# A change to a kernel

A Trainium2 kernel in raw Bass. Each change is traced through the code before it is run; then its result is given, and at the end why.

## The inputs

From the reference program:

~~~python
kernel_name = 'mk_gnn_ffn_d4_gnn_r32_2f7deb'
~~~

The reference program's inputs, by name, type and shape:

~~~text
x: float32 [625, 256]
src: int32 [10000]
dst: int32 [10000]
edge_type_2: int32 [10000]
L0_gnn_W_l: float32 [256, 256]
L0_gnn_W_r: float32 [256, 256]
L0_gnn_b_r: float32 [256]
L0_ffn_ln1_w: float32 [256]
L0_ffn_ln2_w: float32 [256]
L0_ffn_wq: float32 [256, 256]
L0_ffn_wk: float32 [128, 256]
L0_ffn_wv: float32 [128, 256]
L0_ffn_wo: float32 [256, 256]
L0_ffn_router_w: float32 [8, 256]
L0_ffn_w1: float32 [8, 682, 256]
L0_ffn_w2: float32 [8, 256, 682]
L0_ffn_w3: float32 [8, 682, 256]
L1_gnn_W_rel: float32 [2, 256, 256]
L1_gnn_b_rel: float32 [2, 256]
L1_gnn_W_ih: float32 [1024, 256]
L1_gnn_b_ih: float32 [1024]
L1_gnn_b_hh: float32 [1024]
L1_gnn_W1: float32 [128, 256]
L1_gnn_b1: float32 [128]
L1_gnn_W2: float32 [128, 128]
L1_gnn_b2: float32 [128]
L1_gnn_W3: float32 [256, 128]
L1_gnn_b3: float32 [256]
L1_ffn_gamma: float32 [256]
L1_ffn_beta: float32 [256]
L1_ffn_Wr: float32 [256, 8]
L1_ffn_br: float32 [8]
L1_ffn_W1: float32 [8, 256, 512]
L1_ffn_b1: float32 [8, 512]
L1_ffn_W2: float32 [8, 512, 256]
L1_ffn_b2: float32 [8, 256]
L2_gnn_W_u: float32 [8, 256]
L2_gnn_b_u: float32 [8]
L2_gnn_W_v: float32 [8, 256]
L2_ffn_router_w: float32 [8, 256]
L2_ffn_w1: float32 [8, 256, 256]
L2_ffn_b1: float32 [8, 256]
L2_ffn_w2: float32 [8, 256, 256]
L2_ffn_b2: float32 [8, 256]
L3_gnn_dWl1: float32 [3, 256, 256]
L3_gnn_dWr1: float32 [3, 256, 256]
L3_gnn_db1: float32 [3, 256]
L3_gnn_dWl2: float32 [3, 256, 256]
L3_gnn_dWr2: float32 [3, 256, 256]
L3_gnn_db2: float32 [3, 256]
L3_gnn_pool_w: float32 [3, 256]
L3_gnn_uWl1: float32 [2, 256, 256]
L3_gnn_uWr1: float32 [2, 256, 256]
L3_gnn_ub1: float32 [2, 256]
L3_gnn_uWl2: float32 [2, 256, 256]
L3_gnn_uWr2: float32 [2, 256, 256]
L3_gnn_ub2: float32 [2, 256]
L3_ffn_W1: float32 [256, 1024]
L3_ffn_b1: float32 [1024]
L3_ffn_Wg: float32 [1024, 8]
L3_ffn_bg: float32 [8]
L3_ffn_Wd: float32 [8, 1024, 256]
L3_ffn_bd: float32 [8, 256]
~~~

## The kernel

This version passes the check below. Parts that the changes do not touch are left out, as marked.

~~~python
from contextlib import ExitStack
import numpy as np
import concourse.bass as bass
from concourse import mybir
F32 = mybir.dt.float32
BF16 = mybir.dt.bfloat16
F16 = mybir.dt.float16
I32 = mybir.dt.int32
ALU = mybir.AluOpType
ACT = mybir.ActivationFunctionType
AX = mybir.AxisListType
N = 625
D = 256
E = 10000
TP = 125
NT = N // TP
KD = D // 128
# ... lines 18 to 24 left out
ET = E // TP
GE = 4
NG = ET // GE
HALVES = ((0, 375), (375, 250))
HALF_TILES = ((0, 3), (3, 5))
LEVELS = (625, 313, 157, 79)
SLOTS = 128
# ... lines 32 to 54 left out
def tiles(n):
    return [(t, t * TP, min(TP, n - t * TP)) for t in range(-(-n // TP))]
class Fields:
    def __init__(self, *fields):
        self.at, self.size = {}, 0
# ... lines 60 to 65 left out
CONST = Fields(("ident", 128), ("ones", 128), ("iota", 626), ("cos", NT * 64), ("sin", NT * 64),
               ("causal", TP), ("before", TP), ("before8", 64), ("groups", 2 * NG), ("cummean", 3 * 313))
ROWS = Fields(("l0_b_r", D), ("l1_b_rel", 2 * D), ("l1_b3", D))
ROWS3 = Fields(*[(f"l3_db{k}_{i}", D) for i in range(3) for k in (1, 2)],
              *[(f"l3_ub{k}_{i}", D) for i in range(2) for k in (1, 2)])
COLS = Fields(("ln1_w", KD), ("ln2_w", KD), ("b_rel", 2 * KD), ("b_ih", 6), ("b_hh", 6), ("g_b1", 1), ("g_b2", 1),
              ("gamma", KD), ("beta", KD), ("l3_b1", 8), ("b_u", 1), ("l1_br", 1), ("l3_bg", 1))
W0 = Fields(("wl", KD * D), ("wr", KD * D), ("wqkv", KD * 512), ("wo", KD * D), ("router", KD * NX))
W1 = Fields(("w_rel", 2 * KD * D), ("w_ih", KD * 768), ("w1", KD * 128), ("w2", 128), ("w3", D))
WR = Fields(("l1", KD * NX), ("l2", KD * NX), ("l3", 8 * NX), ("wu", KD * NX), ("wv", KD * NX))
WG = Fields(*[(f"d{m}{k}_{i}", KD * D) for i in range(3) for k in (1, 2) for m in "lr"],
            *[(f"u{m}{k}_{i}", KD * D) for i in range(2) for k in (1, 2) for m in "lr"])
SLOT0 = KD * (2 * FULL0 + TAIL0) + M0 * D
def build(nc, io, out):
    with ExitStack() as ctx:
        def sb(name, shape, dt=F32):
            return ctx.enter_context(nc.sbuf_tensor(name, shape, dt))
        def sem(name):
            return ctx.enter_context(nc.semaphore(name))
        const = sb("const", [128, CONST.size])
        rows = sb("rows", [128, ROWS.size])
        cols = sb("cols", [128, COLS.size])
        w0 = sb("w0", [128, max(W0.size, KD * 1024)])
        w1 = sb("w1", [128, W1.size])
        rows3 = w1[:, 0:ROWS3.size]
        wr = sb("wr", [128, WR.size])
        b2s = sb("b2s", [NX, 3 * D])
        poolw = sb("poolw", [128, 3 * D])
        X = sb("X", [TP, NT, D])
        XN = sb("XN", [TP, NT, D])
        XWE = sb("XWE", [TP, NT, D + 1])
        ROOT = sb("ROOT", [TP, NT, D])
        XT = sb("XT", [128, KD, N])
        ST = sb("ST", [128, KD, N])
        AT = sb("AT", [TP, NT, N])
        MB = sb("MB", [128, NT * N])
        arena = sb("arena", [128, max(2 * NT * N, WG.size)])
        ring = sb("ring", [128, 2, SLOT0])
        HT = sb("HT", [128, 8 * N])
        col = sb("col", [TP, 256])
        gate = sb("gate", [TP, 6, NT, NX])
        comb = sb("comb", [TP, NT, NX])
        combT = sb("combT", [NX, N])
        silu = sb("silu", [128, 2, 375])
# ... lines 110 to 116 stand in the diff
            sem(x) for x in ("power_set", "cell_in", "tanh_in", "tanh_in_read", "tanh_out"))
        A0T = arena[0:TP, 0:NT * N].rearrange("p (t n) -> p t n", t=NT)
        A1T = arena[0:TP, NT * N:2 * NT * N].rearrange("p (t n) -> p t n", t=NT)
        AR = (A0T, A1T)
        PS = ctx.enter_context(nc.psum_tensor("PS", [128, 8, 512], F32))
        PF = PS[:, :, :].rearrange("p b n -> p (b n)")
        ident = CONST(const, "ident")
# ... lines 124 to 131 stand in the diff
        dve_full, dve_free = sem("dve_full"), sem("dve_free")
# ... lines 133 to 145 stand in the diff
        hid_full, hid_free, y_full, y_used = ({L: sem(f"{x}{L}") for L in (2,)}
                                              for x in ("hid_full", "hid_free", "y_full", "y_used"))
        silu_ready = sem("silu_ready")
# ... lines 149 to 170 left out
        rows_in, x_biased, skip_biased = sem("rows_in"), sem("x_biased"), sem("skip_biased")
# ... lines 172 to 175 left out
        def view(tensor, at, parts, *shape):
            size = int(np.prod(shape))
            v = tensor[0:parts, at:at + size]
            if len(shape) == 2:
                v = v.rearrange("p (a b) -> p a b", a=shape[0])
            if len(shape) == 3:
                v = v.rearrange("p (a b c) -> p a b c", a=shape[0], b=shape[1])
# ... lines 183 to 195 stand in the diff
        qk = view(MB, 0, TP, NT, 384)
        vv = view(MB, NT * 384, TP, NT, 128)
        rope = view(ROOT[:, :, :].rearrange("p t n -> p (t n)"), 0, TP, 2, 384)
        ahead_mask = scratch[:, 0:N]
        msg = (XWE, ROOT)
        lstm = view(HT, 0, 128, 6, N)
        XH = view(HT, 0, TP, NT, NX * 33)
        larger = view(HT, NT * NX * 33, TP, 2, N)
# ... lines 204 to 213 left out
        shift = [view(col, 200 + 16 * j, TP, 2, NT) for j in range(2)]
# ... lines 215 to 217 left out
        XL = {1: view(MB, 0, TP, 3, D), 2: view(MB, 768, TP, 2, D), 3: view(MB, 1280, TP, 1, D)}
# ... lines 219 to 222 left out
        ADJ = {1: view(HT, 2 * NT * 313, TP, 3, 313), 2: view(HT, (2 * NT + 3) * 313, TP, 2, 157)}
# ... lines 224 to 306 left out
        def _(pe):
# ... lines 308 to 313 left out
            def dve_bank():
                if n["v"] >= 4:
                    pe.wait_ge(dve_free, n["v"] - 3)
                n["v"] += 1
                return 4 + (n["v"] - 1) % 4
            def emptied():
                pe.wait_ge(act_free, n["a"])
                pe.wait_ge(dve_free, n["v"])
# ... lines 322 to 324 left out
            def transposes(src, rows_=N, wait=True, busy=0):
                ts = tiles(rows_)
                for part in (ts[:4], ts[4:]):
# ... lines 328 to 332 left out
                    for t, c0, c in part:
                        if wait:
                            n["xn"] += 1
                            pe.wait_ge(xn_ready, n["xn"])
                        mm = [pe.transpose(PS[:, banks[k], c0 - part[0][1]:c0 - part[0][1] + c],
                                           src[0:c, t, k * 128:(k + 1) * 128], ident[0:c, 0:c]) for k in range(KD)]
                    mm[0].then_inc(dve_full, 1)
                    mm[1].then_inc(act_full, 1)
            def root_tile(bank, src_t, wr_, c0, c):
                for k in range(KD):
# ... lines 343 to 354 stand in the diff
                                       start=(s == 0), stop=(s == len(ts) - 1))
                    mm.then_inc(dve_full, 1)
            def sage(src_t, adj, wl, wr_, rows_):
                for t, c0, c in tiles(rows_):
                    root_tile(act_bank(), src_t, wl, c0, c).then_inc(act_full, 1)
                for t, c0, c in tiles(rows_):
                    root_tile(dve_bank(), src_t, wr_, c0, c).then_inc(dve_full, 1)
                sage_sums(adj, rows_)
            def logits(src_t, w, kk):
# ... lines 364 to 368 left out
                mm.then_inc(dve_full, 1)
# ... lines 370 to 381 left out
            def bias2(which):
                pe.wait_ge(comb_ready, which)
                for part in (range(4), range(4, 5)):
# ... lines 385 to 388 left out
                    mm.then_inc(act_full, 1)
                pe.wait_ge(act_free, n["a"])
                if which == 2:
                    pe.wait_ge(y_used[2], 5 + NX * NT)
                for t in range(NT):
                    bank = dve_bank()
                    pe.matmul(PS[0:TP, bank, 0:D], combT[:, t * TP:(t + 1) * TP], b2s[:, (which - 1) * D:which * D],
                              start=True, stop=True).then_inc(dve_full, 1)
            def y_out(L, i, b, hid, w2, blocks, h_tiles):
                for t in h_tiles:
                    if t % 2 == 0:
                        pe.wait_ge(y_used[L], i * 10 + (5 * b + min(t + 2, NT)))
                    for k in range(blocks):
                        mm = pe.matmul(PS[0:TP, 5 + t // 2, (t % 2) * D:(t % 2 + 1) * D],
                                       hid[:, k, t * TP:(t + 1) * TP], w2[:, k, :],
# ... lines 404 to 460 stand in the diff
                wqkv = wv(w0, W0, "wqkv", KD)
                for t, c0, c in tiles(N):
                    bank = dve_bank()
                    for k in range(KD):
                        mm = pe.matmul(PS[0:c, bank, :], XT[:, k, c0:c0 + c], wqkv[:, k, :],
                                       start=(k == 0), stop=(k == KD - 1))
                    mm.then_inc(dve_full, 1)
                for t, c0, c in tiles(N):
# ... lines 469 to 475 left out
                    mm.then_inc(dve_full, 1)
# ... lines 477 to 490 left out
                def turn(s):
# ... lines 492 to 496 left out
                    for kb in range(t + 1):
                        bank, at = (4 + j, kb * 128) if kb < 4 else (7, j * 128)
# ... lines 499 to 900 left out
            def layer3_moe():
# ... lines 902 to 949 left out
                    down(i)
                pe.wait_ge(ys_taken[3], BLOCKS[3])
# ... lines 952 to 958 stand in the diff
            layer1_moe()
            layer2_gnn()
# ... lines 961 to 964 left out
        def _(dve):
            n = {"v": 0, "chain": 0, "norm": 0}
            def link(ins):
                n["chain"] += 1
                ins.then_inc(chain, 1)
                dve.wait_ge(chain, n["chain"])
            def taken(ins):
                ins.then_inc(dve_free, 1)
            def bank():
                n["v"] += 1
                dve.wait_ge(dve_full, n["v"])
                return 4 + (n["v"] - 1) % 4
            def own_banks():
                dve.wait_ge(dve_free, n["v"])
            def rstd(power_base):
                n["norm"] += 1
                power_base.then_inc(var_ready, 1)
                dve.wait_ge(rstd_ready, n["norm"])
            def turned(pt):
                return PF[0:TP, pt * 512:pt * 512 + NT * 128].rearrange("p (k n) -> p k n", k=NT)[:, :, 0:TP]
            stats = col[:, 32:32 + NT * 6].rearrange("p (t s) -> p t s", t=NT)
# ... lines 986 to 994 left out
            def layer_norm(src, dst, signal, measured=False, times=1.0, plus=1e-5):
# ... lines 996 to 1031 left out
            def take_transposes(dst, rows_=N, scale=None, bias=None):
                ts = tiles(rows_)
                for part in (ts[:4], ts[4:]):
                    if not part:
                        continue
                    c0, c1 = part[0][1], part[-1][1] + part[-1][2]
                    b = bank()
                    if scale is None:
                        taken(dve.tensor_copy(dst[:, 0, c0:c1], PS[:, b, 0:c1 - c0]))
                    elif bias is None:
                        taken(dve.tensor_scalar(dst[:, 0, c0:c1], PS[:, b, 0:c1 - c0], scale[:, 0:1], None, ALU.mult))
                    else:
                        taken(dve.tensor_scalar(dst[:, 0, c0:c1], PS[:, b, 0:c1 - c0], scale[:, 0:1], bias[:, 0:1],
                                                ALU.mult, ALU.add))
            def take_projected(rows_):
                for t, c0, c in tiles(rows_):
                    b = bank()
                    taken(dve.tensor_copy(XWE[0:c, t, 0:D], PS[0:c, b, 0:D]))
# ... lines 1050 to 1055 left out
            def sage(rows_, level, first, finish):
                ts = tiles(rows_)
                rd = 80 + 8 * level
                for t, c0, c in ts:
                    b = bank()
                    if first:
                        link(dve.tensor_scalar(col[0:c, 120 + t:121 + t], PS[0:c, b, D:D + 1], 1.0, None, ALU.max))
                        link(dve.reciprocal(col[0:c, rd + t:rd + t + 1], col[0:c, 120 + t:121 + t]))
                    ins = dve.scalar_tensor_tensor(ROOT[0:c, t, :], PS[0:c, b, 0:D], col[0:c, rd + t:rd + t + 1],
                                                   ROOT[0:c, t, :], ALU.mult, ALU.add)
                    taken(ins)
                    own_banks()
                    finish(t, c)
# ... lines 1069 to 1074 left out
            def chained():
                dve.wait_ge(chain, n["chain"])
# ... lines 1077 to 1249 left out
            def experts(L):
                with dve.Fori(0, NX // 2) as i:
                    for b in range(2):
                        add_expert(L, i, b, range(NT))
# ... lines 1254 to 1341 stand in the diff
                layer_and_rms_norm()
                take_transposes(XT, scale=COLS(cols, "ln1_w"))
                cos = CONST(const, "cos", TP).rearrange("p (t n) -> p t n", t=NT)
                sin = CONST(const, "sin", TP).rearrange("p (t n) -> p t n", t=NT)
                for t in range(NT):
                    b = bank()
                    src = PS[0:TP, b, 0:384].rearrange("p (h n) -> p h n", h=6)
# ... lines 1349 to 1510 left out
                def shifts(h, t0, t1):
                    j = h % 2
                    link(dve.scalar_tensor_tensor(bent[j][:, t0:t1], umax[j][:, t0:t1], -0.2, v08[:, t0:t1, h],
                                                  ALU.mult, ALU.add))
                    link(dve.scalar_tensor_tensor(shift[j][:, 0, t0:t1], umax[j][:, t0:t1], -1.0, bent[j][:, t0:t1],
                                                  ALU.mult, ALU.min))
                    dve.tensor_tensor(shift[j][:, 1, t0:t1], shift[j][:, 0, t0:t1], v08[:, t0:t1, h],
                                      ALU.subtract).then_inc(shift_ready, 1)
# ... lines 1519 to 1640 left out
                        dve.tensor_scalar(PT[0:c, t, 0:kept], CONST(const, "iota", TP)[0:c, 0:kept], own, None,
                                          ALU.is_equal).then_inc(perm_ready, 1)
# ... lines 1643 to 1668 left out
            def layer3_moe():
# ... lines 1670 to 1686 left out
                for t in range(NT):
                    b = bank()
                    taken(dve.tensor_tensor(X[:, t, :], X[:, t, :], PS[0:TP, b, 0:D], ALU.add))
                own_banks()
                mix_rows(3)
            def own_norm():
# ... lines 1693 to 1699 stand in the diff
            layer1_moe()
            layer2_gnn()
# ... lines 1702 to 1705 left out
        def _(act):
# ... lines 1707 to 1709 left out
            def bank():
                n["a"] += 1
                act.wait_ge(act_full, n["a"])
                return (n["a"] - 1) % 4
            def take_transposes(dst, rows_=N, scale=None, bias=None):
                ts = tiles(rows_)
                for part in (ts[:4], ts[4:]):
                    if not part:
                        continue
                    c0, c1 = part[0][1], part[-1][1] + part[-1][2]
                    b = bank()
                    act.activation(dst[:, 1, c0:c1], PS[:, b, 0:c1 - c0], ACT.Identity,
                                   scale=1.0 if scale is None else scale[:, 1:2],
                                   bias=0.0 if bias is None else bias[:, 1:2]).then_inc(act_free, 1)
            def take_projected(rows_):
                for t, c0, c in tiles(rows_):
                    b = bank()
                    act.activation(XWE[0:c, t, 0:D], PS[0:c, b, 0:D], ACT.Copy).then_inc(act_free, 1)
            def feature_major(m_blocks, func, dst, bias):
                for m in range(m_blocks):
                    for c0, c in HALVES:
                        b = bank()
                        act.activation(dst(m)[:, c0:c0 + c], PS[:, b, 0:c], func, bias=bias(m)).then_inc(act_free, 1)
            def take_logits(name):
                for c0, c in HALVES:
                    b = bank()
                    act.activation(combT[:, c0:c0 + c], PS[0:NX, b, 0:c], ACT.Identity,
                                   bias=COLS(cols, name, NX)).then_inc(act_free, 1)
            def gating(L):
# ... lines 1739 to 1753 stand in the diff
                rsum = col[:, 164:166]
                rinv = col[:, 166:168]
                def weigh(s):
# ... lines 1757 to 1761 left out
                    act.activation(probs[:, j, 0:keys], PF[0:TP, j * 1024:j * 1024 + keys], ACT.Exp,
                                   bias=nmx[:, j:j + 1], scale=0.125, accum_out=rsum[:, j:j + 1]).then_inc(probs_ready, 1)
                def normalise(s):
# ... lines 1765 to 1767 left out
                    act.activation(probs[:, j, 0:keys], probs[:, j, 0:keys], ACT.Identity,
                                   scale=rinv[:, j:j + 1]).then_inc(scaled_ready, 1)
# ... lines 1770 to 1943 left out
            def layer3_moe():
# ... lines 1945 to 1957 left out
                for i in range(BLOCKS[3]):
# ... lines 1959 to 1961 left out
                    act.activation(xs[3][i % 2][:, 0:4, :], PS[:, 2 * (i % 2), :].rearrange("p (m n) -> p m n", m=4),
                                   ACT.Copy).then_inc(left_taken, 1)
                turn_comb()
            edges()
            act.wait_ge(small_in, 16 * 5)
# ... lines 1967 to 1975 left out
        def _(pool):
            pool.memset(power[:, :], -0.5).then_inc(power_set, 1)
            pool.wait_ge(power_set, 1)
            def rstd(j):
                pool.wait_ge(var_ready, j + 1)
                pool.tensor_tensor(col[:, 8:8 + NT], col[:, 0:NT], power[:, :], ALU.pow).then_inc(rstd_ready, 1)
            def bias_to_x(bias, normed):
# ... lines 1983 to 1990 stand in the diff
            pool.iota(number_i[:, 1:1 + MOST], [[SLOTS, MOST]], base=2 * N + 2 * NT,
# ... lines 1992 to 1997 stand in the diff
                               ALU.pow).then_inc(rstd_ready, 1)
            rstd(2)
# ... lines 2000 to 2028 left out
            pool.wait_ge(small_in, 16 * 5)
            pool.memset(wuv, 0.0).then_inc(wuv_ready, 1)
            pool.wait_ge(wuv_ready, 1)
            for at, name in ((0, "wu"), (32, "wv")):
                pool.tensor_copy(wuv[:, :, at:at + NX], wv(wr, WR, name, KD)).then_inc(wuv_ready, 1)
            for j in range(5, 9):
                rstd(j)
            pool.wait_ge(gnn3_in, 96)
            bias_to_x(ROWS3(rows3, "l3_ub2_0", TP), 8 * NT)
            for i in range(2):
                pool.wait_ge(perm_ready, pooled_tiles[i])
                for t, c0, c in tiles(LEVELS[i]):
                    pool.wait_ge(skip_ready, NT * i + t + 1)
                    pool.tensor_tensor(SKIP[i][0:c, t, :], SKIP[i][0:c, t, :],
                                       ROWS3(rows3, f"l3_ub1_{i}", TP)[0:c, :], ALU.add).then_inc(skip_biased, 1)
            rstd(9)
# ... lines 2045 to 2057 stand in the diff
            br = COLS.at["l1_br"][0]
            sp.dma_start(route[:, 304:304 + NX], io["cols"][0:NX, br:br + 1].rearrange("e o -> o e").broadcast_to([128, NX]),
                         allow_slow_non_contiguous=True).then_inc(router_in, 16)
            sp.dma_start(poolw[:, :], io["poolw"].broadcast_to([128, 3 * D])).then_inc(small_in, 16)
            def gnn3_part(j):
                part = WG.size // 5
                if j < 5:
                    sp.dma_start(arena[:, j * part:(j + 1) * part],
                                 io["gnn3"][:, j * part:(j + 1) * part]).then_inc(gnn3_in, 16)
                else:
                    sp.dma_start(rows3, io["rows3"].broadcast_to([128, ROWS3.size])).then_inc(gnn3_in, 16)
            def experts(L, size):
# ... lines 2070 to 2075 left out
                sp.wait_ge(act_free, hidden_turned["uv"])
# ... lines 2077 to 2186 left out
    put("iota", np.tile(np.arange(626), (128, 1)))
# ... lines 2188 to 2199 left out
    put("groups", np.tile(np.concatenate([NG - g, g + 1]), (128, 1)))
# ... lines 2201 to 2259 left out
    arrays, io = {}, {}
    for name, v in host.items():
        arrays[f"in_{name}"] = np.ascontiguousarray(v)
        io[name] = nc.dram_tensor(f"in_{name}", v.shape, mybir.dt.from_np(v.dtype), kind="ExternalInput").ap()
# ... lines 2264 to 2266 left out
~~~

## The check

Each version is built for the chip and then run in the instruction-level simulator with its race detector on. The run must end, and the outputs must be finite and agree with the reference within bounds. A version can fail by a data race, a semaphore race, a deadlock, NaN or inf, wrong values, a read of memory that it has not written, or a refusal by the build. The simulator fills memory that was never written with NaN and refuses most reads of bytes that still belong to an earlier tile.

## Change 1, to the kernel above

~~~diff
--- before.py
+++ after.py
@@ -110,7 +110,11 @@
         zeros = sb("zeros", [1, 512], BF16)
         bsum = sb("bsum", [128, 6])
         ranges = sb("ranges", [1, 3 * NT], I32)
-        inside_ready, ranges_ready = sem("inside_ready"), sem("ranges_ready")
+        inside_ready, counted, ranges_ready = sem("inside_ready"), sem("counted"), sem("ranges_ready")
+        patterns_out, patterns_ready, groups_in, tables_in = (
+            sem(x) for x in ("patterns_out", "patterns_ready", "groups_in", "tables_in"))
+        src_in, dst_in, means_ready, var_taken, root_added = (
+            sem(x) for x in ("src_in", "dst_in", "means_ready", "var_taken", "root_added"))
         power = sb("power", [TP, NT])
         scratch = sb("scratch", [TP, 2 * NT * NX * NX])
         power_set, cell_in, tanh_in, tanh_in_read, tanh_out = (
@@ -124,8 +128,8 @@
         ones = CONST(const, "ones")
         def wv(tensor, fields, name, k):
             return fields(tensor, name).rearrange("p (k n) -> p k n", k=k)
-        const_in, w0_in, x_in, edges_in, small_in, gnn3_in, w1_3_in = (
-            sem(n) for n in ("const_in", "w0_in", "x_in", "edges_in", "small_in", "gnn3_in", "w1_3_in"))
+        const_in, w0_in, x_in, type_in, small_in, gnn3_in, w1_3_in = (
+            sem(n) for n in ("const_in", "w0_in", "x_in", "type_in", "small_in", "gnn3_in", "w1_3_in"))
         slot_in = [sem(f"slot_in{b}") for b in range(2)]
         out_done = sem("out_done")
         act_full, act_free = sem("act_full"), sem("act_free")
@@ -133,13 +137,12 @@
         chain = sem("chain")
         onehots, edge_mm = sem("onehots"), sem("edge_mm")
         adj_full, adj_copied, adj_copied_act = sem("adj_full"), sem("adj_copied"), sem("adj_copied_act")
+        assert GE * NG == ET
         var_ready, rstd_ready = sem("var_ready"), sem("rstd_ready")
         xn_ready = sem("xn_ready")
         gnn_weights_used = sem("gnn_weights_used")
         layer_done = sem("layer_done")
         zeros_ready, at_ready, rope_ready = sem("zeros_ready"), sem("at_ready"), sem("rope_ready")
-        root_full = sem("root_full")
-        root_ready = sem("root_ready")
         scores_full, nmax_ready, probs_ready = sem("scores_full"), sem("nmax_ready"), sem("probs_ready")
         pt_full, pt_copied, y_out_full, y_taken = (sem(x) for x in ("pt_full", "pt_copied", "y_out_full", "y_taken"))
         logit_ready, exp_ready, comb_ready = sem("logit_ready"), sem("exp_ready"), sem("comb_ready")
@@ -183,13 +186,20 @@
             return v
         gate64 = view(scratch, 0, TP, 2, NT, NX * NX)
         nodes = view(MB, 0, TP, 3 * ET).bitcast(I32).rearrange("p (a e) -> p a e", a=3)
-        nodef = view(MB, 3 * ET, TP, 3, ET)
+        srcf = view(MB, 3 * ET, TP, ET)
+        keyf = view(MB, 4 * ET, TP, ET)
+        dstf = view(MB, 5 * ET, TP, ET)
         iota16 = view(MB, 6 * ET, TP, 313).bitcast(F16)
+        target16 = view(MB, 6 * ET + 313, TP, NT * TP).bitcast(F16).rearrange("p (d c) -> p d c", d=NT)
         src_hot = HT[0:TP, 0:GE * 313].bitcast(BF16).rearrange("p (q n) -> p q n", q=GE)
         dst_hot = HT[0:TP, GE * 313:GE * (313 + TP)].bitcast(BF16).rearrange("p (q n) -> p q n", q=GE)
-        inside = view(HT, 2000, TP, NT, ET)
-        local = view(HT, 2400, TP, NT, ET)
-        work = HT[0:1, 2800:2800 + 3 * NT * NG + 4 * NT]
+        inside = HT[0:TP, 1760:1760 + NT * ET // 2].bitcast(BF16).rearrange("p (d e) -> p d e", d=NT)
+        inside_flat = inside.rearrange("p d e -> p (d e)")
+        above = HT[0:TP, 1960:1960 + (NT + 1) * ET // 2].bitcast(BF16).rearrange("p (d e) -> p d e", d=NT + 1)
+        numbers = view(HT, 2200, TP, 626 + 2 * NT * TP).bitcast(I32)
+        sums = view(HT, 2200, TP, NT - 1, D + 1)
+        work = HT[0:1, 4100:4100 + 3 * NT * NG + 4 * NT]
+        AB = arena[0:TP, 0:2 * NT * N].rearrange("p (r t n) -> p r t n", r=2, t=NT)
         qkT = view(HT, 0, 128, 3, N)
         probs = view(HT, 3 * N, TP, 2, N)
         pT = [view(HT, 5 * N, TP, NT, 2 * TP), view(ST[:, :, :].rearrange("p k n -> p (k n)"), 0, TP, NT, 2 * TP)]
@@ -343,12 +353,10 @@
                     mm = pe.matmul(PS[0:c, bank, 0:D], src_t[:, k, c0:c0 + c], wr_[:, k, :],
                                    start=(k == 0), stop=(k == KD - 1))
                 return mm
-            def sage_sums(adj, rows_, adj_tiles=False):
+            def sage_sums(adj, rows_):
                 ts = tiles(rows_)
                 emptied()
                 for t, c0, c in ts:
-                    if adj_tiles:
-                        pe.wait_ge(at_ready, t + 1)
                     bank = dve_bank()
                     for s, s0, sc in ts:
                         mm = pe.matmul(PS[0:c, bank, 0:D + 1], adj[0:sc, s, c0:c0 + c], XWE[0:sc, s, :],
@@ -404,57 +412,84 @@
                                        start=(k == 0), stop=(k == blocks - 1))
                     mm.then_inc(y_full[L], 1)
             def edges():
-                pe.wait_ge(const_in, 16)
-                pe.wait_ge(inside_ready, NT)
-                for d in range(NT):
-                    mm = pe.matmul(PS[0:1, 7, d * ET:(d + 1) * ET], ones[0:TP, 0:1], inside[:, d, :],
-                                   start=True, stop=True)
-                mm.then_inc(dve_full, 4)
-                n["v"] = 4
-                transposes(XN)
-                pe.wait_ge(w0_in, 16)
-                emptied()
-                for t, c0, c in tiles(N):
-                    root_tile(dve_bank(), XT, wv(w0, W0, "wl", KD), c0, c).then_inc(dve_full, 1)
-                emptied()
-                pe.wait_ge(ranges_ready, 1)
-                for d in range(NT):
+                pe.wait_ge(inside_ready, 2)
+                mm = pe.matmul(PS[0:1, 7, 0:NT * ET], above[:, 0, 0:1], inside_flat, start=True, stop=True)
+                mm.then_inc(dve_full, 7)
+                n["v"] = 7
+                for _ in range(24):
+                    pe.matmul(PS[0:TP, 6, 0:2 * TP], inside_flat[:, 0:TP], inside_flat[:, 0:2 * TP], start=True, stop=True)
+                wl, wr_ = wv(w0, W0, "wl", KD), wv(w0, W0, "wr", KD)
+                def side_bank():
+                    if n["a"] >= 2:
+                        pe.wait_ge(act_free, n["a"] - 1)
+                    n["a"] += 1
+                    return 7 - (n["a"] - 1) % 2
+                def turn_nodes(ts):
+                    for k in range(KD):
+                        bank = side_bank()
+                        for t in ts:
+                            pe.wait_ge(xn_ready, t + 1)
+                            mm = pe.transpose(PS[:, bank, (t - ts[0]) * TP:(t - ts[0] + 1) * TP],
+                                              XN[:, t, k * 128:(k + 1) * 128], ident[0:TP, 0:TP])
+                        mm.then_inc(act_full, 1)
+                def sum_tile(t, bank):
+                    pe.wait_ge(at_ready, t + 1)
+                    pe.wait_ge(act_free, 9)
+                    for s in range(NT):
+                        mm = pe.matmul(PS[0:TP, bank, 0:D + 1], AT[:, s, t * TP:(t + 1) * TP], XWE[:, s, :],
+                                       start=(s == 0), stop=(s == NT - 1))
+                    return mm
+                def beside(d):
+                    if d == 0:
+                        pe.wait_ge(const_in, 16)
+                        turn_nodes(range(4))
+                        turn_nodes(range(4, 5))
+                        n["xn"] = NT
+                    if d == 1:
+                        pe.wait_ge(w0_in, 16)
+                        pe.wait_ge(act_free, n["a"])
+                        for t in range(NT):
+                            root_tile(side_bank(), XT, wl, t * TP, TP).then_inc(act_full, 1)
+                    if d == 2:
+                        for t in range(NT):
+                            root_tile(side_bank(), XT, wr_, t * TP, TP).then_inc(act_full, 1)
+                    for t in {2: (0, 1), 3: (2,), 4: (3,)}.get(d, ()):
+                        sum_tile(t, side_bank()).then_inc(act_full, 1)
+                    if d == 4:
+                        sum_tile(4, dve_bank()).then_inc(dve_full, 1)
+                def limits(d):
+                    if d == 1:
+                        pe.wait_ge(ranges_ready, 2)
                     start = pe.value_load(ranges[0:1, d:d + 1], min_val=0, max_val=NG - 1)
                     stop = pe.value_load(ranges[0:1, NT + d:NT + d + 1], min_val=1, max_val=NG)
-                    shift = pe.value_load(ranges[0:1, 2 * NT + d:2 * NT + d + 1], min_val=0, max_val=NT * NG)
-                    if d:
-                        pe.wait_ge(adj_copied, d)
-                        pe.wait_ge(adj_copied_act, d)
-                    else:
+                    if d == 0:
+                        return start, stop, NG - start
+                    return start, stop, pe.value_load(ranges[0:1, 2 * NT + d:2 * NT + d + 1], min_val=0, max_val=NT * NG)
+                pe.wait_ge(ranges_ready, 1)
+                start, stop, shift = limits(0)
+                for d in range(NT):
+                    base = 3 * (d % 2)
+                    if d >= 2:
+                        pe.wait_ge(adj_copied_act, d - 1)
+                    if d == 0:
                         pe.wait_ge(zeros_ready, 1)
-                    for m in range(NT):
-                        pe.matmul(PS[0:TP, m, 0:2 * TP], zeros[:, 0:TP], zeros[:, 0:2 * TP], start=True, stop=False)
+                    for b, c in ((0, 4 * TP), (1, 4 * TP), (2, 2 * TP)):
+                        pe.matmul(PS[0:TP, base + b, 0:c], zeros[:, 0:TP], zeros[:, 0:c], start=True, stop=False)
                     with pe.Fori(start, stop) as i:
                         for q in range(GE):
                             pe.wait_ge(onehots, shift * GE + i * GE + (q + 1))
                             for m in range(NT):
-                                mm = pe.matmul(PS[0:TP, m, 0:2 * TP], src_hot[:, q, m * TP:(m + 1) * TP],
-                                               dst_hot[:, q, :], start=False, stop=False)
+                                mm = pe.matmul(PS[0:TP, base + m // 2, m % 2 * 2 * TP:(m % 2 + 1) * 2 * TP],
+                                               src_hot[:, q, m * TP:(m + 1) * TP], dst_hot[:, q, :],
+                                               start=False, stop=False)
                             mm.then_inc(edge_mm, 1)
-                    for m in range(NT):
-                        mm = pe.matmul(PS[0:TP, m, 0:2 * TP], zeros[:, 0:TP], zeros[:, 0:2 * TP],
-                                       start=False, stop=True)
+                    for b, c in ((0, 4 * TP), (1, 4 * TP), (2, 2 * TP)):
+                        mm = pe.matmul(PS[0:TP, base + b, 0:c], zeros[:, 0:TP], zeros[:, 0:c], start=False, stop=True)
                     mm.then_inc(adj_full, 1)
-                    if d >= 3:
-                        pe.wait_ge(root_ready, d - 2)
-                    for k in range(KD):
-                        pe.matmul(PS[0:TP, 5 + d % 3, 0:D], XT[:, k, d * TP:(d + 1) * TP],
-                                  wv(w0, W0, "wr", KD)[:, k, :], start=(k == 0), stop=False)
-                    if d == 0:
-                        pe.wait_ge(rows_in, 16)
-                    pe.matmul(PS[0:TP, 5 + d % 3, 0:D], ones[0:1, 0:TP], ROWS(rows, "l0_b_r", 1),
-                              start=False, stop=True).then_inc(root_full, 1)
-                pe.wait_ge(root_ready, NT)
-                pe.wait_ge(adj_copied, NT)
-                pe.wait_ge(adj_copied_act, NT)
-            def layer0_gnn():
-                pe.wait_ge(small_in, 16 * 5)
-                sage_sums(AT, N, adj_tiles=True)
+                    if d + 1 < NT:
+                        start, stop, shift = limits(d + 1)
+                    beside(d)
+                pe.wait_ge(act_free, n["a"])
             def layer0_attention():
                 transposes(ROOT, busy=18)
                 emptied()
@@ -952,7 +987,7 @@
                 bias2(3)
             pe.sem_inc(edge_mm, GE * NG + GE)
             edges()
-            layer0_gnn()
+            pe.wait_ge(small_in, 16 * 5)
             layer0_attention()
             layer0_moe()
             layer1_gnn()
@@ -1254,88 +1289,111 @@
                 dve.wait_ge(y_used[L], 5 + NX * NT)
             def edges():
                 dve.sem_inc(onehots, GE * NG)
+                n["norm"] = 1
                 dve.memset(zeros[:, :], 0.0).then_inc(zeros_ready, 1)
-                dve.wait_ge(x_in, 16)
-                layer_norm(X, XN, True)
-                dve.wait_ge(const_in, 16)
-                dve.tensor_copy(iota16, CONST(const, "iota", TP))
+                dve.memset(above[:, 0, :], 1.0).then_inc(inside_ready, 1)
+                dve.memset(above[:, NT, :], 0.0)
                 dve.memset(XWE[:, :, D:D + 1], 1.0)
                 dve.memset(no_edge, -NEG)
-                dve.wait_ge(edges_in, 48)
-                link(dve.tensor_copy(nodef, nodes))
-                for d in range(NT):
-                    ins = dve.tensor_scalar(local[:, d, :], nodef[:, 1, :], -float(d * TP), None, ALU.add)
+                dve.wait_ge(patterns_out, 2)
+                dve.tensor_copy(iota16, numbers[:, 0:626]).then_inc(patterns_ready, 1)
+                dve.tensor_copy(target16.rearrange("p d c -> p (d c)"), numbers[:, 626:626 + 2 * NT * TP]
+                                ).then_inc(patterns_ready, 1)
+                dve.wait_ge(dst_in, 32)
+                link(dve.tensor_copy(dstf, nodes[:, 1, :]))
+                for d in range(1, NT):
+                    ins = dve.tensor_scalar(above[:, d, :], dstf, float(d * TP), None, ALU.is_ge)
                 link(ins)
-                for d in range(NT):
-                    ins = dve.tensor_scalar(scratch[:, d * ET:(d + 1) * ET], local[:, d, :], 0.0, None, ALU.is_ge)
-                link(ins)
-                for d in range(NT):
-                    dve.scalar_tensor_tensor(inside[:, d, :], local[:, d, :], float(TP),
-                                             scratch[:, d * ET:(d + 1) * ET], ALU.is_lt,
-                                             ALU.mult).then_inc(inside_ready, 1)
-                dve.wait_ge(inside_ready, NT)
-                for d in range(NT):
-                    ins = dve.scalar_tensor_tensor(local[:, d, :], nodef[:, 2, :], float(TP), local[:, d, :],
-                                                   ALU.mult, ALU.add)
-                link(ins)
-                for d in range(NT):
-                    ins = dve.scalar_tensor_tensor(local[:, d, :], local[:, d, :], 1.0, inside[:, d, :],
-                                                   ALU.add, ALU.mult)
-                link(ins)
-                link(dve.tensor_scalar(local, local, -1.0, None, ALU.add))
-                dve.wait_ge(dve_full, 4)
-                n["v"] = 4
+                dve.tensor_tensor(inside, above[:, 0:NT, :], above[:, 1:NT + 1, :], ALU.subtract).then_inc(inside_ready, 1)
+                dve.wait_ge(groups_in, 16)
+                dve.wait_ge(dve_full, 7)
+                n["v"] = 7
                 found = work[:, 0:NT * NG].rearrange("p (d g) -> p d g", d=NT)
-                first, last = (work[:, (1 + j) * NT * NG:(2 + j) * NT * NG].rearrange("p (d g) -> p d g", d=NT)
-                               for j in range(2))
+                ends = work[:, NT * NG:3 * NT * NG].rearrange("p (a d g) -> p a d g", a=2, d=NT)
                 lim = work[:, 3 * NT * NG:3 * NT * NG + 4 * NT].rearrange("p (a d) -> p a d", a=4)
                 dve.tensor_reduce(found, PS[0:1, 7, 0:NT * ET].rearrange("p (d g q) -> p d g q", d=NT, q=GE), AX.X,
-                                  ALU.add).then_inc(dve_free, 4)
-                dve.wait_ge(dve_free, 4)
-                take_transposes(XT)
-                link(dve.tensor_scalar(found, found, 0.0, None, ALU.is_gt))
+                                  ALU.add).then_inc(dve_free, 7)
+                dve.wait_ge(dve_free, 7)
                 weights = CONST(const, "groups", 1).rearrange("p (a g) -> p a g", a=2)
-                for j, v in enumerate((first, last)):
-                    link(dve.tensor_tensor(v, found, weights[:, j:j + 1, :].broadcast_to([1, NT, NG]), ALU.mult))
-                    link(dve.tensor_reduce(lim[:, j, :], v, AX.X, ALU.max))
-                link(dve.tensor_scalar(lim[:, 0, :], lim[:, 0, :], 1.0, None, ALU.max))
-                link(dve.tensor_scalar(lim[:, 0, :], lim[:, 0, :], -1.0, float(NG), ALU.mult, ALU.add))
-                link(dve.tensor_scalar(lim[:, 3, :], lim[:, 0, :], 1.0, None, ALU.add))
-                link(dve.tensor_tensor(lim[:, 1, :], lim[:, 1, :], lim[:, 3, :], ALU.max))
-                link(dve.tensor_tensor(lim[:, 3, :], lim[:, 1, :], lim[:, 0, :], ALU.subtract))
-                link(dve.memset(lim[:, 2, :], float(NG)))
-                for d in range(1, NT):
-                    link(dve.tensor_tensor(lim[:, 2, d:d + 1], lim[:, 2, d - 1:d], lim[:, 3, d - 1:d], ALU.add))
-                link(dve.tensor_tensor(lim[:, 2, :], lim[:, 2, :], lim[:, 0, :], ALU.subtract))
-                dve.tensor_copy(ranges[:, :], lim[:, 0:3, :].rearrange("p a d -> p (a d)")).then_inc(ranges_ready, 1)
-                take_projected(N)
+                for a in range(2):
+                    ins = dve.scalar_tensor_tensor(ends[:, a], found, 0.0, weights[:, a:a + 1, :].broadcast_to([1, NT, NG]),
+                                                   ALU.is_gt, ALU.mult)
+                link(ins)
+                link(dve.tensor_reduce(lim[:, 0:2, :], ends, AX.X, ALU.max))
+                link(dve.tensor_scalar(lim[:, 0, :], lim[:, 0, :], 1.0, -1.0, ALU.max, ALU.mult))
+                link(dve.tensor_scalar(lim[:, 0, :], lim[:, 0, :], float(NG), None, ALU.add))
+                link(dve.scalar_tensor_tensor(lim[:, 1, :], lim[:, 0, :], 1.0, lim[:, 1, :], ALU.add, ALU.max))
+                dve.tensor_copy(ranges[:, 0:2 * NT], lim[:, 0:2, :].rearrange("p a d -> p (a d)")).then_inc(ranges_ready, 1)
+                dve.wait_ge(src_in, 32)
+                dve.tensor_copy(srcf, nodes[:, 0, :]).then_inc(chain, 1)
+                dve.wait_ge(type_in, 32)
+                dve.tensor_copy(keyf, nodes[:, 2, :]).then_inc(chain, 1)
+                n["chain"] += 2
+                chained()
+                link(dve.scalar_tensor_tensor(keyf, keyf, float(N), dstf, ALU.mult, ALU.add))
+                dve.wait_ge(patterns_ready, 2)
                 dve.wait_ge(ranges_ready, 1)
-                for d in range(NT):
+                def limits(d):
+                    if d == 1:
+                        dve.wait_ge(ranges_ready, 2)
                     start = dve.value_load(ranges[0:1, d:d + 1], min_val=0, max_val=NG - 1)
                     stop = dve.value_load(ranges[0:1, NT + d:NT + d + 1], min_val=1, max_val=NG)
-                    shift = dve.value_load(ranges[0:1, 2 * NT + d:2 * NT + d + 1], min_val=0, max_val=NT * NG)
+                    if d == 0:
+                        return start, stop, NG - start
+                    return start, stop, dve.value_load(ranges[0:1, 2 * NT + d:2 * NT + d + 1], min_val=0, max_val=NT * NG)
+                def shifts():
+                    link(dve.tensor_tensor(lim[:, 3, :], lim[:, 1, :], lim[:, 0, :], ALU.subtract))
+                    link(dve.memset(lim[:, 2, :], float(NG)))
+                    for d in range(1, NT):
+                        link(dve.tensor_tensor(lim[:, 2, d:d + 1], lim[:, 2, d - 1:d], lim[:, 3, d - 1:d], ALU.add))
+                    link(dve.tensor_tensor(lim[:, 2, :], lim[:, 2, :], lim[:, 0, :], ALU.subtract))
+                    dve.tensor_copy(ranges[:, 2 * NT:3 * NT], lim[:, 2, :]).then_inc(ranges_ready, 1)
+                def both_types(d):
+                    cut = slice(d * TP, (d + 1) * TP)
+                    dve.wait_ge(adj_copied_act, d + 1)
+                    dve.tensor_tensor(AT[:, :, cut], A0T[:, :, cut], A1T[:, :, cut], ALU.add).then_inc(at_ready, 1)
+                def finish(t, of):
+                    link(dve.tensor_scalar(col[0:TP, 120 + t:121 + t], of[:, D:D + 1], 1.0, None, ALU.max))
+                    link(dve.reciprocal(col[0:TP, 80 + t:81 + t], col[0:TP, 120 + t:121 + t]))
+                    dve.wait_ge(root_added, t + 2)
+                    ins = dve.scalar_tensor_tensor(X[:, t, :], of[:, 0:D], col[0:TP, 80 + t:81 + t], X[:, t, :],
+                                                   ALU.mult, ALU.add)
+                    link(ins)
+                    ins = dve.bn_stats(stats[:, t, :], X[:, t, :])
+                    return ins
+                def finish_taken(t):
+                    dve.wait_ge(act_free, 15 + t)
+                    return finish(t, sums[:, t, :])
+                start, stop, shift = limits(0)
+                for d in range(NT):
                     with dve.Fori(start, stop) as i:
                         for q in range(GE):
                             j = bass.ds(i * GE + q, 1)
                             dve.wait_ge(edge_mm, shift * GE + i * GE + (q + 1))
-                            dve.tensor_scalar(src_hot[:, q, :], iota16, nodef[:, 0, j], None, ALU.is_equal)
-                            dve.tensor_scalar(dst_hot[:, q, :], iota16[:, 0:2 * TP], local[:, d, j], None,
+                            dve.tensor_scalar(src_hot[:, q, :], iota16, srcf[:, j], None, ALU.is_equal)
+                            dve.tensor_scalar(dst_hot[:, q, :], target16[:, d, :], keyf[:, j], None,
                                               ALU.is_equal).then_inc(onehots, 1)
-                    dve.wait_ge(adj_full, d + 1)
-                    for r in range(2):
-                        ins = dve.tensor_copy(AR[r][:, 3:NT, d * TP:(d + 1) * TP], PS[0:TP, 3:NT, r * TP:(r + 1) * TP])
-                    ins.then_inc(adj_copied, 1)
-                dve.wait_ge(adj_copied, NT)
-                dve.wait_ge(adj_copied_act, NT)
-                for d in range(NT):
-                    cut = slice(d * TP, (d + 1) * TP)
-                    dve.tensor_tensor(AT[:, :, cut], A0T[:, :, cut], A1T[:, :, cut], ALU.add).then_inc(at_ready, 1)
-            def layer0_gnn():
-                dve.wait_ge(at_ready, NT)
-                dve.wait_ge(root_ready, NT)
-                sage(N, 0, True, add_to_x)
-                chained()
-                link(dve.bn_stats(stats[:, NT - 1, :], X[:, NT - 1, :]))
+                    if d == 0:
+                        shifts()
+                    if d + 1 < NT:
+                        start, stop, shift = limits(d + 1)
+                    if d:
+                        both_types(d - 1)
+                    for t in {3: (0,), 4: (1, 2)}.get(d, ()):
+                        finish_taken(t)
+                dve.wait_ge(adj_full, NT)
+                cut = slice((NT - 1) * TP, N)
+                dve.tensor_copy(AB[:, :, 2:4, cut], PS[0:TP, 1, 0:4 * TP].rearrange("p (m r c) -> p r m c", m=2, r=2))
+                dve.tensor_copy(AB[:, :, 4, cut], PS[0:TP, 2, 0:2 * TP].rearrange("p (r c) -> p r c", r=2)
+                                ).then_inc(adj_copied, 1)
+                dve.wait_ge(adj_copied, 1)
+                both_types(NT - 1)
+                finish_taken(NT - 2)
+                b = bank()
+                dve.wait_ge(act_free, 18)
+                ins = finish(NT - 1, PS[0:TP, b, 0:D + 1])
+                taken(ins)
+                own_banks()
             def layer0_attention():
                 dve.memset(ahead_mask[:, 0:N - TP], 0.0)
                 dve.tensor_copy(ahead_mask[:, N - TP:N], CONST(const, "causal", TP))
@@ -1693,7 +1751,7 @@
                 link(dve.tensor_copy(col[:, 16:17], col[:, 0:1]))
             edges()
             dve.wait_ge(small_in, 16 * 5)
-            layer0_gnn()
+            dve.wait_ge(tables_in, 32)
             layer0_attention()
             layer0_moe()
             layer1_gnn()
@@ -1739,15 +1797,54 @@
                 act.wait_ge(logit_ready, L + 1)
                 act.activation(gate[:, 1], gate[:, 1], ACT.Exp).then_inc(exp_ready, 1)
             def edges():
-                take_transposes(XT)
-                for d in range(NT):
+                total, neg_mean, squares, shift = (col[:, a:a + NT] for a in (24, 32, 40, 48))
+                act.wait_ge(x_in, 32)
+                for t in range(NT):
+                    ins = act.activation(XN[:, t, :], X[:, t, :], ACT.Copy, accum_out=total[:, t:t + 1])
+                ins.then_inc(means_ready, 1)
+                act.wait_ge(means_ready, 1)
+                act.activation(neg_mean, total, ACT.Copy, scale=-1.0 / D).then_inc(means_ready, 1)
+                act.wait_ge(means_ready, 2)
+                for t in range(NT):
+                    ins = act.activation(XN[:, t, :], X[:, t, :], ACT.Square, bias=neg_mean[:, t:t + 1],
+                                         accum_out=squares[:, t:t + 1])
+                ins.then_inc(var_ready, 1)
+                act.wait_ge(rstd_ready, 1)
+                for t in range(NT):
+                    act.activation(XN[:, t, :], X[:, t, :], ACT.Identity, scale=col[:, 8 + t:9 + t],
+                                   bias=shift[:, t:t + 1]).then_inc(xn_ready, 1)
+                def take(dst, src):
+                    b = n["a"]
+                    n["a"] += 1
+                    act.wait_ge(act_full, n["a"])
+                    act.activation(dst, PS[0:dst.shape[0], 7 - b % 2, 0:src], ACT.Copy).then_inc(act_free, 1)
+                def adjacency(d):
+                    cut = slice(d * TP, (d + 1) * TP)
+                    base = 3 * (d % 2)
                     act.wait_ge(adj_full, d + 1)
-                    for r in range(2):
-                        ins = act.activation(AR[r][:, 0:3, d * TP:(d + 1) * TP], PS[0:TP, 0:3, r * TP:(r + 1) * TP],
+                    for b in range(2 if d < NT - 1 else 1):
+                        ins = act.activation(AB[:, :, 2 * b:2 * b + 2, cut],
+                                             PS[0:TP, base + b, 0:4 * TP].rearrange("p (m r c) -> p r m c", m=2, r=2),
+                                             ACT.Copy)
+                    if d < NT - 1:
+                        ins = act.activation(AB[:, :, 4, cut], PS[0:TP, base + 2, 0:2 * TP].rearrange("p (r c) -> p r c", r=2),
                                              ACT.Copy)
                     ins.then_inc(adj_copied_act, 1)
-                    act.wait_ge(root_full, d + 1)
-                    act.activation(ROOT[:, d, :], PS[0:TP, 5 + d % 3, 0:D], ACT.Copy).then_inc(root_ready, 1)
+                for d in range(NT):
+                    adjacency(d)
+                    if d == 0:
+                        for k in range(KD):
+                            take(XT[:, k, 0:4 * TP], 4 * TP)
+                        for k in range(KD):
+                            take(XT[:, k, 4 * TP:N], TP)
+                    if d == 1:
+                        for t in range(NT):
+                            take(XWE[:, t, 0:D], D)
+                    if d == 2:
+                        for t in range(NT):
+                            take(ROOT[:, t, :], D)
+                    for t in {2: (0, 1), 3: (2,), 4: (3,)}.get(d, ()):
+                        take(sums[:, t, :], D + 1)
             def layer0_attention():
                 take_transposes(XT, scale=COLS(cols, "ln1_w"))
                 nmx = col[:, 162:164]
@@ -1983,8 +2080,18 @@
                 pool.wait_ge(xn_ready, normed)
                 pool.tensor_tensor(X[:, :, :], X[:, :, :], bias.unsqueeze(1).broadcast_to([TP, NT, D]),
                                    ALU.add).then_inc(x_biased, 1)
-            rstd(0)
+            pool.iota(numbers[:, 0:626], [[1, 626]], base=0, channel_multiplier=0).then_inc(patterns_out, 1)
+            pool.iota(numbers[:, 626:626 + 2 * NT * TP].rearrange("p (d r c) -> p d r c", d=NT, r=2),
+                      [[TP, NT], [N, 2], [1, TP]], base=0, channel_multiplier=0).then_inc(patterns_out, 1)
+            neg_mean, squares, shift = (col[:, a:a + NT] for a in (32, 40, 48))
+            pool.wait_ge(var_ready, 1)
+            pool.tensor_scalar(col[:, 0:NT], squares, 1.0 / D, 1e-5, ALU.mult, ALU.add).then_inc(var_taken, 1)
+            pool.wait_ge(var_taken, 1)
+            pool.tensor_tensor(col[:, 8:8 + NT], col[:, 0:NT], power[:, :], ALU.pow).then_inc(var_taken, 1)
+            pool.wait_ge(var_taken, 2)
+            pool.tensor_tensor(shift, neg_mean, col[:, 8:8 + NT], ALU.mult).then_inc(rstd_ready, 1)
             pool.wait_ge(const_in, 16)
+            pool.wait_ge(tables_in, 32)
             pool.tensor_tensor(upper, CONST(const, "before", TP), ident[0:TP, 0:TP], ALU.add).then_inc(pattern_ready, 1)
             pool.tensor_copy(ones16, ones[0:TP, 0:TP]).then_inc(pattern_ready, 1)
             pool.iota(number_i[:, 0:1], [[0, 1]], base=1, channel_multiplier=1).then_inc(numbered, 1)
@@ -1992,6 +2099,14 @@
                       channel_multiplier=1).then_inc(numbered, 1)
             pool.wait_ge(numbered, 2)
             pool.tensor_copy(number, number_i).then_inc(pattern_ready, 1)
+            pool.wait_ge(rows_in, 16)
+            pool.wait_ge(xn_ready, NT)
+            pool.tensor_tensor(X[:, :, :], X[:, :, :], ROWS(rows, "l0_b_r", TP).unsqueeze(1).broadcast_to([TP, NT, D]),
+                               ALU.add).then_inc(root_added, 1)
+            pool.wait_ge(root_added, 1)
+            for t in range(NT):
+                pool.wait_ge(act_free, 10 + t)
+                pool.tensor_tensor(X[:, t, :], X[:, t, :], ROOT[:, t, :], ALU.add).then_inc(root_added, 1)
             pool.wait_ge(var_ready, 2)
             two = col[:, 0:208].rearrange("p (a n) -> p a n", a=2)
             pool.tensor_tensor(two[:, :, 8:8 + NT], two[:, :, 0:NT], power[:, :].unsqueeze(1).broadcast_to([TP, 2, NT]),
@@ -2045,13 +2160,22 @@
             exchange(3)
         @block.sync
         def _(sp):
-            sp.dma_start(X[:, :, :], io["x"]).then_inc(x_in, 16)
-            sp.dma_start(nodes[:, 0, :], io["src"]).then_inc(edges_in, 16)
-            sp.dma_start(nodes[:, 1, :], io["dst"]).then_inc(edges_in, 16)
-            sp.dma_start(nodes[:, 2, :], io["etype"]).then_inc(edges_in, 16)
-            sp.dma_start(const[:, :], io["const"]).then_inc(const_in, 16)
+            def in_rows(dst, src, signal):
+                for p0, p1 in ((0, 120), (120, TP)):
+                    sp.dma_start(dst[p0:p1], src[p0:p1]).then_inc(signal, 16)
+            in_rows(nodes[:, 1, :], io["dst"], dst_in)
+            g0 = CONST.at["groups"][0]
+            g1 = g0 + 2 * NG
+            sp.dma_start(const[0:1, g0:g1], io["const"][0:1, g0:g1]).then_inc(groups_in, 16)
+            in_rows(X, io["x"], x_in)
+            in_rows(nodes[:, 0, :], io["src"], src_in)
+            in_rows(nodes[:, 2, :], io["etype"], type_in)
+            c0, c1 = CONST.at["iota"][0], CONST.at["cos"][0]
+            sp.dma_start(const[:, 0:c0], io["const"][:, 0:c0]).then_inc(const_in, 16)
             sp.dma_start(w0[:, 0:W0.size], io["w0"]).then_inc(w0_in, 16)
             sp.dma_start(rows[:, :], io["rows"].broadcast_to([128, ROWS.size])).then_inc(rows_in, 16)
+            for a, b in ((c1, g0), (g1, CONST.size)):
+                sp.dma_start(const[:, a:b], io["const"][:, a:b]).then_inc(tables_in, 16)
             for dst, name in ((cols[:, :], "cols"), (w1[:, :], "w1"),
                               (wr[:, :], "wr"), (b2s[:, :], "b2s")):
                 sp.dma_start(dst, io[name]).then_inc(small_in, 16)
~~~

### Trace

1. Hunks in order.
- Semaphores: `counted`, `patterns_*`, `groups_in`, `tables_in`, `src_in`, `dst_in`, `means_ready`, `var_taken`, `root_added`, `type_in` are added. `edges_in`, `root_full`, `root_ready` are removed.
- Views: `srcf`, `keyf`, `dstf`, `target16` in MB; `inside`, `above`, `numbers`, `sums`, `work` in HT; `AB` over arena.
- PE: `sage_sums` loses `adj_tiles`. `edges()` is rewritten over bank sets 0–2, 3–5 and side banks 7 and 6. `layer0_gnn` is folded in.
- DVE: new masks, limits, one-hots and finish of layer 0.
- ACT: first layer norm, adjacency copies, takes from the side banks.
- Pool: two iotas into `numbers`, first rstd, bias and root added to X.
- SP: row-split loads. `const` is no longer loaded whole but by column ranges.

2. Do the HT and MB views overlap? ET=80, NG=20, GE=4. HT: `src_hot` 0–1252, `dst_hot` 1252–1752, `inside` 1760–1960, `above` 1960–2200, `numbers` 2200–4076, `work` 4100–4420, all under 5000. `sums` 2200–3228 lies on `numbers`. The first `take(sums...)` follows PE's `sum_tile`, which follows `at_ready`, which DVE raises after its `wait_ge(patterns_ready, 2)`, so both reads of `numbers` have finished. MB: `nodes` 0–240, the float rows 240–480, `iota16` 480–793, `target16` 793–1418, under 3125. Disjoint where it matters.

3. Do the one-hot targets match? Pool's pattern `[[TP, NT], [N, 2], [1, TP]]` gives 125d + 625r + c. The key is `etype*625 + dst`, at most 1249, exact in fp16. Column r*125+c of `dst_hot` is therefore type r, node 125d+c. PE places block m at bank base+m//2, offset m%2*250, and ACT's rearrange `(m r c)` reads it so. Correct.

4. Are the adjacency banks reused safely? d=0 uses 0–2, d=1 uses 3–5, d=2 returns to 0–2 after `pe.wait_ge(adj_copied_act, 1)`. d=4 waits for 3, so the copies of d=2 are done. At d=4 ACT copies bank 0 and DVE copies banks 1 and 2, different banks. `both_types(4)` needs `adj_copied` 1 and `adj_copied_act` 5. Ordered.

5. Do the side-bank counts agree? PE raises `act_full` 4 times for the transposes, 5 for wl (9), 5 for wr (14), 2 at d=2 (16), one each at d=3 (17) and d=4 (18). ACT takes in that order, from bank `7 - b % 2`, the same alternation. `sum_tile` waits `act_free` 9, which is all of XWE. `finish_taken(t)` waits 15+t. Pool waits 10+t, the five ROOT tiles.

6. Can the DVE-side sum in bank 7 meet ACT reading take 17 there? With n["v"]=7, `dve_bank()` returns 4+7%4=7. `sum_tile(4)` first waits `at_ready` 5. DVE raises that after `finish_taken(2)`, which waited `act_free` 17. The chain closes it. Bank 7 earlier holds the group counts; `found` is reduced before `ranges_ready`, on which PE waits before its first side bank. The 24 warm matmuls to bank 6 are nobody's operand, and PE's later write there is in issue order.

7. Does the first norm hang or race? ACT waits `x_in` 32, two 16s from `in_rows`. `means_ready` goes 1, 2; then `var_ready` 1; pool steps through `var_taken` 1, 2; `rstd_ready` 1 releases ACT. DVE starts with `n["norm"] = 1`, so its next rstd expects 2. `stats` covers col 32 and up, over `neg_mean`, `squares` and `shift`; its first new write follows `act_free` 15, long after ACT's use. Pool changes X after `xn_ready` NT, so ACT no longer reads it, and each `finish` waits `root_added` t+2. Ordered.

8. The loads. `dst_in`, `src_in`, `type_in` each reach 32 and each wait asks for 32. `groups_in` covers only row 0, columns g0 to g1, and its reader takes `CONST(const, "groups", 1)`, row 0. Fine.

9. Which columns of `const` are still written? Fields: ident 0–128, ones 128–256, iota 256–882, then cos, sin, causal, before, before8, groups, cummean. The code has `c0, c1 = CONST.at["iota"][0], CONST.at["cos"][0]`, so c0=256 and c1=882. The first load is `const[:, 0:c0]`, ident and ones. The other pair is `(c1, g0), (g1, CONST.size)`, from cos to before8 and cummean. Columns 256–882, iota, belong to no load, where the removed line was `sp.dma_start(const[:, :], io["const"])`.

10. Does another line need or fill these columns? The DVE copy into `iota16` now reads `numbers`, so that reader moved. The pooling step did not: `dve.tensor_scalar(PT[0:c, t, 0:kept], CONST(const, "iota", TP)[0:c, 0:kept], own, None, ALU.is_equal)`. It compares rank against const columns 256 to 256+kept, with kept 313 at the first level. Pool's new iotas write only `numbers`, in HT; the later pool iota shown writes `number_i`. The host's `put("iota", ...)` fills a DRAM array whose iota columns no longer travel. Left-out lines are the same in both versions, and in the earlier one the whole load supplied these values; no printed line writes them now.

11. What does that read give? The bytes were never written in this run, so the simulator holds NaN there. Were the read let through, is_equal against NaN would make an empty permutation and finite wrong values; but the read itself comes first. It depends on no schedule, since no queue ever carries the data.

12. Weighing: the traced waits in the rewritten edge stage close, among them the bank-7 handover at `sum_tile(4)` through `act_free` 17. The missing iota columns are certain on every schedule and are met at the first pooling at the latest. The forecast is a read of never-written SBUF, with wrong values as the lesser alternative if such a read is tolerated.

Verdict before the run: it reads memory that it has not written, or goes out of bounds (chance of passing: 5 in 100).

### Result

The version read memory that it had not written, or went out of bounds.

~~~text
RuntimeError: Attempt to read data for sbuf tensor const (id: 6) accessed memory that's uninitialized
~~~

## Why change 1 failed

Another version passed the same check. Against the failing version (the hunks that bear on the fault; 6 others are left out):

~~~diff
--- before.py
+++ after.py
@@ -2170,11 +2166,11 @@
             in_rows(X, io["x"], x_in)
             in_rows(nodes[:, 0, :], io["src"], src_in)
             in_rows(nodes[:, 2, :], io["etype"], type_in)
-            c0, c1 = CONST.at["iota"][0], CONST.at["cos"][0]
+            c0 = CONST.at["iota"][0]
             sp.dma_start(const[:, 0:c0], io["const"][:, 0:c0]).then_inc(const_in, 16)
             sp.dma_start(w0[:, 0:W0.size], io["w0"]).then_inc(w0_in, 16)
             sp.dma_start(rows[:, :], io["rows"].broadcast_to([128, ROWS.size])).then_inc(rows_in, 16)
-            for a, b in ((c1, g0), (g1, CONST.size)):
+            for a, b in ((c0, g0), (g1, CONST.size)):
                 sp.dma_start(const[:, a:b], io["const"][:, a:b]).then_inc(tables_in, 16)
             for dst, name in ((cols[:, :], "cols"), (w1[:, :], "w1"),
                               (wr[:, :], "wr"), (b2s[:, :], "b2s")):
~~~

The rule is in the check and the message: bytes must be written before they are read. The change replaced the whole load `sp.dma_start(const[:, :], io["const"])` by column ranges. The fields ident and ones fill columns 0 to 256 and iota fills 256 to 882. With `c0, c1 = CONST.at["iota"][0], CONST.at["cos"][0]`, the loads are `const[:, 0:c0]`, then `(c1, g0)` and `(g1, CONST.size)`, besides row 0 of groups. Columns 256 to 882 belong to no load.

The copy into `iota16` moved to `numbers`, but the pooling line still reads `CONST(const, "iota", TP)[0:c, 0:kept]`. The message names tensor const and uninitialized data, not the instruction. In the earlier kernel the same line was fed by the whole load.

The repair's `(c0, g0)` brings iota back under `tables_in`, and `dve.wait_ge(tables_in, 32)` stands before layer 0's attention. It cures the fault rather than silencing the check.

By the code a chip would be harmed: the comparison would use whatever SBUF held there, so the permutation would be arbitrary (not run).

The trace in hindsight. The forecast was right. Steps 9 and 10 decided it: the column bounds recount to 256 and 882, and the pooling line is the printed reader left behind. Step 10's account of `own` as a rank, and step 12's claim that the read is met at the first pooling at the latest, rest on left-out lines; the message names only const. The result settles step 11's doubt: the read itself is refused before any wrong value counts.

To carry over. When one whole-tensor load is split into column ranges, add the ranges up against the field table, and for each gap look for every remaining reader of that field, not just the one that the change moved.
